# A change to a kernel

A Trainium2 kernel in Tile for eight cores. Each change is traced through the code before it is run; then its result is given, and at the end why.

## The inputs

From the reference program:

~~~python
kernel_name = 'mk_prb_d1_jaxref_r4_582514'
~~~

The reference program's inputs, by name, type and shape, before any split over the cores:

~~~text
L0_attn_x: bfloat16 [4, 1024, 256]
L0_attn_miu_x: bfloat16 [1, 1, 256]
L0_attn_lam: bfloat16 [5, 1, 1, 256]
L0_attn_A: bfloat16 [256, 160]
L0_attn_Bp: bfloat16 [5, 32, 256]
L0_attn_td_miu: bfloat16 [1, 1, 256]
L0_attn_tdA: bfloat16 [256, 64]
L0_attn_tdB: bfloat16 [64, 256]
L0_attn_u: bfloat16 [4, 64]
L0_attn_Wk: bfloat16 [256, 256]
L0_attn_Wv: bfloat16 [256, 256]
L0_attn_Wr: bfloat16 [256, 256]
L0_attn_Wo: bfloat16 [256, 256]
L0_attn_Wg1: bfloat16 [256, 160]
L0_attn_Wg2: bfloat16 [160, 256]
L0_attn_gamma: bfloat16 [256]
L0_attn_beta: bfloat16 [256]
L0_ffn_Wr: bfloat16 [256, 8]
L0_ffn_br: bfloat16 [8]
L0_ffn_W1: bfloat16 [8, 256, 512]
L0_ffn_b1: bfloat16 [8, 512]
L0_ffn_W2: bfloat16 [8, 512, 256]
L0_ffn_b2: bfloat16 [8, 256]
~~~

## The kernel

This version passes the check below. Parts that the changes do not touch are left out, as marked.

~~~python
import numpy as np
import ml_dtypes
from concourse import bass, mybir
from concourse.libnrt import (
    PhysicalAddress,
    get_dma_mask_from_physical,
    logical_to_physical_core_id,
)
BF = mybir.dt.bfloat16
F32 = mybir.dt.float32
U8 = mybir.dt.uint8
AF = mybir.ActivationFunctionType
OP = mybir.AluOpType
AX = mybir.AxisListType
C, H, E, NT = 256, 512, 8, 512
NTYPE = 8
def input_shard_spec():
    return {}
def _consts():
    t = np.arange(128)
    tm = np.zeros((128, NTYPE, 128), np.float32)
    for n, l in enumerate(range(1, 7)):
# ... lines 23 to 49 left out
def kernel(tc, ins, outs):
# ... lines 51 to 53 left out
    def u16(a):
        return np.ascontiguousarray(a).view(np.uint16)
# ... lines 56 to 85 left out
    with sb as P, pq as Q, pf as PF:
        x_own = P.tile([128, 4, C], BF, name="x_own")
        x_l = P.tile([128, 5, C], BF, name="x_l")
        ca = P.tile([128, 168], BF, name="ca")
        cb = P.tile([128, 1760], BF, name="cb")
# ... lines 91 to 97 left out
        def lrows(first, p, s):
            return bass.AP(x2d.tensor, x2d.offset + first * C, [[C, p], [819 * C, s], [1, C]])
# ... lines 100 to 115 left out
        prmA = P.tile([12, 128], BF, name="prmA")
        prmB = P.tile([6, 128], BF, name="prmB")
        a_w = P.tile([128, 2, 160], BF, name="a_w")
        bpz = P.tile([128, 4, C], BF, name="bpz")
        nc.vector.memset(bpz[:].rearrange("p a b -> p (a b)").bitcast(F32), 0.0)
        bp4 = P.tile([32, C], BF, name="bp4")
        def rowsp(ap):
            return ap.rearrange("(a p) -> a p", p=128)
# ... lines 124 to 138 left out
        wr8 = P.tile([128, 2, E], BF, name="wr8")
        nc.sync.dma_start(out=wr8[:], in_=ins["L0_ffn_Wr"][:].rearrange("(k p) n -> p k n", p=128))
        wraw = {}
        def wload(n):
            wraw[n] = P.tile([128, 2, C], BF, name="raw" + n)
            nc.sync.dma_start(
                out=wraw[n][:], in_=ins["L0_attn_" + n][:].rearrange("(k p) n -> p k n", p=128)
            )
        wload("Wk")
        wload("Wv")
        tda = P.tile([128, 2, 64], BF, name="tda")
        nc.sync.dma_start(out=tda[:], in_=ins["L0_attn_tdA"][:].rearrange("(k p) n -> p k n", p=128))
        brb = P.tile([128, E], BF, name="brb")
        nc.sync.dma_start(out=brb[:], in_=ins["L0_ffn_br"][:].unsqueeze(0).to_broadcast([128, E]))
        nc.sync.dma_start(out=cb[:], in_=d_cb[:])
        tdb = P.tile([65, C], BF, name="tdb")
# ... lines 155 to 159 left out
        w1 = P.tile([128, E, 2, H], BF, name="w1")
        w2 = P.tile([128, E, 4, C], BF, name="w2")
        b1f = P.tile([128, E * H], BF, name="b1f")
        b2 = P.tile([8, C], BF, name="b2")
        def w1load(e):
            nc.sync.dma_start(
                out=w1[:, e : e + 2],
                in_=ins["L0_ffn_W1"][e : e + 2].rearrange("e (k p) h -> p e k h", p=128),
            )
        w1load(2)
        w1load(0)
        wg1 = P.tile([128, 2, 160], BF, name="wg1")
        nc.sync.dma_start(out=wg1[:], in_=ins["L0_attn_Wg1"][:].rearrange("(k p) n -> p k n", p=128))
        wg2a = P.tile([128, C], BF, name="wg2a")
        nc.sync.dma_start(out=wg2a[:], in_=ins["L0_attn_Wg2"][0:128, :])
        wg2b = P.tile([32, C], BF, name="wg2b")
# ... lines 176 to 185 left out
        epsr = P.tile([128, 2], F32, name="epsr")
        nc.vector.memset(epsr[:, 0:1], 1e-5)
        nc.vector.memset(epsr[:, 1:2], 4e-5)
        ones = P.tile([128, 128], BF, name="ones")
        nc.vector.memset(ones[:], 1.0)
        zed = P.tile([1, 640], BF, name="zed")
        nc.vector.memset(zed[:], 0.0)
        s0b = P.tile([128, 2, 64], BF, name="s0b")
        nc.vector.memset(s0b[:], 0.0)
        def one():
            return Q.tile([128, 512], F32, name="one", tag="one")
        def fone():
            return PF.tile([128, 512], F32, name="fone", tag="f")
        st = P.tile([128, 9, 6], F32, name="st")
        mv = P.tile([128, 9, 2], F32, name="mv")
        nc.vector.memset(mv[:], 1.0)
        rs = P.tile([128, 9], F32, name="rs")
        rows = [106, 105, 105, 105, 105, 128, 128, 128, 128]
        xn_l = P.tile([128, 5, C], BF, name="xn_l")
        xn_o = P.tile([128, 4, C], BF, name="xn_o")
        def xin(i):
            return x_l[: rows[i], i, :] if i < 5 else x_own[:, i - 5, :]
        def stats(lo, hi):
            for i in range(lo, hi):
                nc.vector.bn_stats(st[: rows[i], i, :], xin(i))
                nc.vector.bn_aggr(mv[: rows[i], i, :], st[: rows[i], i, :])
            nc.scalar.activation(
                rs[:, lo:hi], mv[:, lo:hi, 1], AF.Abs_reciprocal_sqrt, bias=epsr[:, 0:1]
            )
# ... lines 215 to 221 left out
        junk = P.tile([1, 2], F32, name="junk")
        nc.scalar.activation(junk[:, 0:1], rs[0:1, 8:9], AF.Tanh)
        pcA = P.tile([128, 12], F32, name="pcA")
        pcB = P.tile([128, 6], F32, name="pcB")
        pt = PF.tile([128, 64], BF, name="pt", tag="f")
        nc.tensor.transpose(pt[:, 0:12], prmA[:], idt[0:12, 0:12])
        nc.scalar.copy(pcA[:], pt[:, 0:12])
        om = P.tile([128, 2], F32, name="om")
        nc.scalar.activation(om[:], pcA[:, 10:12], AF.Copy, bias=1.0, scale=-1.0)
        a1 = P.tile([128, 2, 160], BF, name="a1")
        a2 = P.tile([128, 2, 160], BF, name="a2")
        for ct in range(2):
# ... lines 234 to 239 left out
        onesr = P.tile([128, 512], BF, name="onesr")
        nc.gpsimd.memset(onesr[:], 1.0)
        hw = P.tile([65, 512], BF, name="hw")
        nc.gpsimd.memset(hw[64:65, :], 1.0)
        kz = P.tile([128, 2, 16, 2, 32], BF, name="kz")
        mlz = P.tile([128, 2, 2, 16, 2, 32], BF, name="mlz")
        ml = P.tile([128, 4, 2, 512], BF, name="ml")
        a_full = P.tile([128, 2, 8, 128], BF, name="a_full")
        a32 = P.tile([128, 2, 8, 32], BF, name="a32")
        nc.gpsimd.memset(kz[:].rearrange("p a k h x -> p (a k h x)").bitcast(F32), 0.0)
        for n in range(2):
            nc.gpsimd.memset(mlz[:, n].rearrange("p a k h x -> p (a k h x)").bitcast(F32), 0.0)
        nc.gpsimd.memset(ml[:, 0:2].rearrange("p a b c -> p (a b c)").bitcast(F32), 0.0)
        nc.gpsimd.memset(a_full[:].rearrange("p a b c -> p (a b c)").bitcast(F32), 0.0)
        nc.gpsimd.memset(a32[:].rearrange("p a b c -> p (a b c)").bitcast(F32), 0.0)
        xrT = P.tile([128, 2, 512], BF, name="xrT")
        t = Q.tile([128, 2, 512], BF, name="tr", tag="one")
        for ct in range(2):
            for i in range(4):
                nc.tensor.transpose(
                    t[:, ct, i * 128 : i * 128 + 128], x_own[:, i, ct * 128 : ct * 128 + 128], idt
                )
        nc.scalar.copy(xrT[:], t[:])
        def wtrans(n, eng):
            t = PF.tile([128, 2, C], BF, name="wt", tag="f")
            for it in range(2):
                for ot in range(2):
                    nc.tensor.transpose(
                        t[:, it, ot * 128 : ot * 128 + 128],
                        wraw[n][:, ot, it * 128 : it * 128 + 128],
                        idt,
                    )
            o = P.tile([128, 2, C], BF, name="T" + n)
            eng(o[:], t[:])
            return o
        wkT = wtrans("Wk", nc.scalar.copy)
        wvT = wtrans("Wv", nc.scalar.copy)
        xlT = P.tile([128, 2, 5, 106], BF, name="xlT")
        for ct in range(2):
            t = Q.tile([128, 5, 106], BF, name="tl", tag="one")
# ... lines 280 to 286 left out
            nc.vector.tensor_tensor(
                xlT[:, ct, :, 0:2],
                xlT[:, ct, :, 0:2],
                dyn[:, 0:10].rearrange("p (s a) -> p s a", a=2),
                OP.mult,
            )
        for i in range(4):
            nc.vector.tensor_scalar(
                xn_o[:, i, :], xin(5 + i), mv[:, 5 + i, 0:1], rs[:, 5 + i : 6 + i], OP.subtract, OP.mult
            )
        xnT = P.tile([128, 2, 514], BF, name="xnT")
        t = Q.tile([128, 2, 512], BF, name="to", tag="one")
        for ct in range(2):
            for i in range(4):
                nc.tensor.transpose(
                    t[:, ct, i * 128 : i * 128 + 128], xn_o[:, i, ct * 128 : ct * 128 + 128], idt
                )
        nc.vector.tensor_copy(xnT[:, 0, 2:514], t[:, 0])
        nc.scalar.copy(xnT[:, 1, 2:514], t[:, 1])
        for ct in range(2):
            nc.vector.tensor_scalar(
                xnT[:, ct, 1:2], xlT[:, ct, 0, 105:106], dyn[:, 10:11], None, OP.mult
            )
        baT = P.tile([128, 2, 512], BF, name="baT", tag="baT")
        nc.vector.tensor_tensor(baT[:], xnT[:, :, 1:513], xnT[:, :, 2:514], OP.subtract)
        hT4 = P.tile([128, 104, 5], BF, name="hT4")
        hTg = P.tile([32, 104, 5], BF, name="hTg")
        za = Q.tile([128, 4, 104], F32, name="za", tag="one")
        zb = Q.tile([128, 104], F32, name="zb", tag="one")
        def zmm(dst, s, j, k):
            ct, second = k // 2, k % 2
            nc.tensor.matmul(
                dst,
                lhsT=(a2 if second else a1)[:, ct, 32 * j : 32 * j + 32],
                rhs=xlT[:, ct, s, 0:104] if second else xlT[:, ct, s, 1:105],
                start=(k == 0),
                stop=(k == 3),
            )
        for j in range(5):
            for k in range(4):
                for s in range(4):
                    p = slice(32 * s, 32 * s + 32)
                    zmm(za[p, j] if j < 4 else zb[p], s, j, k)
        nc.scalar.activation(hT4[:, :, 0:4].rearrange("p q j -> p j q"), za[:], AF.Tanh)
        nc.scalar.activation(hT4[:, :, 4], zb[:], AF.Tanh)
# ... lines 332 to 334 left out
        cs = P.tile([128, 8], F32, name="cs")
        lg = P.tile(B48, F32, name="lgs")
        l2 = P.tile(B48, F32, name="l2")
        mx = P.tile([128, 4], F32, name="mx")
        oh = P.tile(B48, BF, name="oh")
        ol = P.tile(B48, BF, name="ol")
        ex = P.tile(B48, F32, name="ex")
        sm = P.tile([128, 4], F32, name="sm")
        pos = P.tile([128, 4], F32, name="pos")
        rni = P.tile([1, 12], mybir.dt.int32, name="rni")
        o8 = P.tile([8, 512], BF, name="o8")
        pm = P.tile([128, 4, 512], BF, name="pm")
        pmT = P.tile([128, 4, 512], BF, name="pmT")
        xs = P.tile([128, 2, 512], BF, name="xs")
        def route_a():
            t = PF.tile([128, 5, 8], F32, name="lg", tag="f")
# ... lines 351 to 359 left out
            nc.vector.tensor_tensor(
                l2[:], mv[:, 5:9, 0:1].to_broadcast(B48), cs[:].unsqueeze(1).to_broadcast(B48), OP.mult
            )
            nc.vector.tensor_tensor(lg[:], t[:, 0:4], l2[:], OP.subtract)
            nc.vector.tensor_tensor(lg[:], lg[:], rs[:, 5:9].unsqueeze(2).to_broadcast(B48), OP.mult)
            nc.vector.tensor_tensor(lg[:], lg[:], brb[:].unsqueeze(1).to_broadcast(B48), OP.add)
            nc.vector.tensor_reduce(mx[:], lg[:], AX.X, OP.max)
            nc.vector.tensor_tensor(lg[:], lg[:], mx[:].unsqueeze(2).to_broadcast(B48), OP.subtract)
            prib = pri.unsqueeze(1).to_broadcast(B48)
            nc.vector.scalar_tensor_tensor(l2[:], lg[:], 0.0, prib, OP.is_ge, OP.mult)
            nc.vector.tensor_reduce(mx[:], l2[:], AX.X, OP.max)
            mxb = mx[:].unsqueeze(2).to_broadcast(B48)
            nc.vector.tensor_tensor(oh[:], l2[:], mxb, OP.is_equal)
            nc.vector.tensor_tensor(ol[:], prib, mxb, OP.is_lt)
            nc.scalar.activation(ex[:], lg[:], AF.Exp)
        def route_b():
            tp = PF.tile([128, 7, 8], F32, name="tp", tag="f")
# ... lines 377 to 383 left out
            for n, rr in enumerate((ol, oh)):
                for q in range(4):
                    nc.tensor.matmul(
                        tp[:, 4 + n], lhsT=ones[:], rhs=rr[:, q], start=(q == 0), stop=(q == 3)
                    )
            nc.vector.tensor_tensor(l2[:], tp[:, 0:4], oh[:], OP.mult)
            nc.vector.tensor_reduce(pos[:], l2[:], AX.X, OP.add)
            t2 = P.tile([1, 3, 8], F32, name="t2")
            t3 = P.tile([1, 2, 8], F32, name="t3")
            rn = P.tile([1, 10], F32, name="rn")
            nc.vector.tensor_copy(t2[:, 0:2], tp[0:1, 4:6])
            V = nc.vector
            V.tensor_tensor(t2[:, 2], t2[:, 0], t2[:, 1], OP.add)
            V.tensor_scalar(rn[:, 0:4], t2[:, 2, 0:4], 1.0, None, OP.max)
            V.tensor_scalar(rn[:, 4:8], t2[:, 0, 4:8], -1.0, 512.0, OP.mult, OP.add)
            V.tensor_scalar(rn[:, 4:8], rn[:, 4:8], 1.0, None, OP.max)
            V.tensor_scalar(t3[:, 0], t2[:, 2], 0.5, None, OP.is_lt)
            V.tensor_scalar(t3[:, 1], t2[:, 0], 511.5, None, OP.is_lt)
            nc.vector.tensor_reduce(rn[:, 8:10], t3[:], AX.X, OP.add)
            V.tensor_scalar(rn[:, 9:10], rn[:, 9:10], -1.0, None, OP.add)
            V.tensor_copy(rni[:, 0:10], rn[:])
            for i in range(4):
                nc.vector.tensor_scalar(pm[:, i], iot, pos[:, i : i + 1], None, OP.is_equal)
            nc.vector.tensor_reduce(sm[:], ex[:], AX.X, OP.add)
            nc.vector.reciprocal(sm[:], sm[:])
        ORDER = (3, 2, 1, 0, 4, 5, 6, 7)
        base = P.tile([128, 4, C], F32, name="base")
        def ffn():
            t = PF.tile([8, 512], BF, name="tg", tag="f")
            for i in range(4):
                nc.tensor.transpose(t[:, i * 128 : i * 128 + 128], oh[:, i], idt)
            nc.scalar.copy(o8[:], t[:])
            yield
            for ct in range(2):
                t = fone()
                for i in range(4):
# ... lines 420 to 423 left out
                    if i == 1:
                        yield
                nc.scalar.copy(xs[:, ct], t[:])
                yield
            eng = [mybir.EngineType.PE]
            lens = nc.values_load_multi_w_load_instructions(
                rni[0:1, 0:8], eng, min_val=1, max_val=512,
                skip_runtime_bounds_check_because="clamped to 1..512 where they are computed",
            )[1]
            ends = nc.values_load_multi_w_load_instructions(
                rni[0:1, 8:10], eng, min_val=0, max_val=7,
                skip_runtime_bounds_check_because="counts of eight flags of which at least one is 0",
            )[1]
            regs = [nc.tensor.shape_register(e) for e in range(E)]
# ... lines 438 to 442 left out
            def cols(ap, e):
                if e >= 4:
                    ap = bass.AP(ap.tensor, ap.offset + 511, [ap.ap[0], (-1, 512)])
                return ap.shape_from_register(regs[e])
            def chain(ps, terms):
                for e in ORDER:
                    for n, (lhsT, rhs) in enumerate(terms):
                        nc.tensor.matmul(
                            cols(ps, e), lhsT=lhsT(e), rhs=cols(rhs, e),
                            start=(n == 0), stop=(n == len(terms) - 1), skip_group_check=True,
                        )
                    yield
                for col, e in ((0, ends[0]), (511, ends[1])):
                    for n, (lhsT, rhs) in enumerate(terms):
                        nc.tensor.matmul(
                            ps[:, col : col + 1], lhsT=lhsT(e), rhs=rhs[:, col : col + 1],
                            start=(n == 0), stop=(n == len(terms) - 1), skip_group_check=True,
                        )
            def pick(w, e, lo):
                return w[:, bass.ds(e * 1024 + lo, 128)]
            w1f = w1[:].rearrange("p e k h -> p (e k h)")
            w2f = w2[:].rearrange("p e k d -> p (e k d)")
            hs = P.tile([128, 4, 512], BF, name="hs")
            for m in range(4):
                hp = fone()
                o = m * 128
                yield from chain(
                    hp[:],
                    [(lambda e, ct=ct: pick(w1f, e, ct * 512 + o), xs[:, ct]) for ct in range(2)]
                    + [(lambda e: b1f[:, bass.ds(e * 512 + o, 128)], onesr[:])],
                )
                nc.scalar.activation(hs[:, m], hp[:], AF.Relu)
            for m in range(4):
                t = PF.tile([128, 512], BF, name="tgm", tag="f")
                for i in range(4):
                    nc.tensor.transpose(
                        t[:, i * 128 : i * 128 + 128], pm[:, i, m * 128 : m * 128 + 128], idt
                    )
                nc.scalar.copy(pmT[:, m], t[:])
                yield
            ysb = P.tile([128, 2, 512], BF, name="ysb")
            for ct in range(2):
                yp = fone()
                yield from chain(
                    yp[:], [(lambda e, m=m: pick(w2f, e, m * 256 + ct * 128), hs[:, m]) for m in range(4)]
                )
                nc.scalar.copy(ysb[:, ct], yp[:])
                yield
            yss = P.tile([128, 4, C], BF, name="yss")
            t = PF.tile([128, 4, C], BF, name="tys", tag="f")
            for ct in range(2):
                for j in range(4):
                    nc.tensor.transpose(
                        t[:, j, ct * 128 : ct * 128 + 128], ysb[:, ct, j * 128 : j * 128 + 128], idt
                    )
                yield
            nc.scalar.copy(yss[:], t[:])
            yield
            for g in range(2):
                t = fone()
                for i2 in range(2):
                    i = 2 * g + i2
                    dst = t[:, i2 * C : i2 * C + C]
                    nc.tensor.matmul(
                        dst, lhsT=o8[:, i * 128 : i * 128 + 128], rhs=b2[:], start=True, stop=False
                    )
                    for j in range(4):
                        nc.tensor.matmul(
                            dst, lhsT=pmT[:, j, i * 128 : i * 128 + 128], rhs=yss[:, j],
                            start=False, stop=(j == 3),
                        )
                    nc.vector.scalar_tensor_tensor(
                        base[:, i], dst, sm[:, i : i + 1], x_own[:, i], OP.mult, OP.add
                    )
                    yield
        gen = ffn()
        def fill(n):
            for _ in range(n):
                next(gen, None)
        dx = {}
        def mix(s):
            rem = (pid * 2) % 5 + s
            d = P.tile([128, 2, 512], BF, name=f"dx{s}", tag=f"dx{s}")
            for ct in range(2):
                m = one()
                if s < 4:
                    nc.tensor.matmul(
                        m[:],
                        lhsT=bpz[:, s, ct * 128 : ct * 128 + 128],
                        rhs=hT4f[:, bass.ds(rem, 512)],
                        start=True,
                        stop=True,
                    )
                else:
                    nc.tensor.matmul(
                        m[:],
                        lhsT=bp4[:, ct * 128 : ct * 128 + 128],
                        rhs=hTgf[:, bass.ds(rem, 512)],
                        start=True,
                        stop=True,
                    )
                nc.vector.scalar_tensor_tensor(
                    d[:, ct], m[:], pcA[:, 2 * s + ct : 2 * s + ct + 1], baT[:, ct], OP.add, OP.mult
                )
            dx[s] = d
            if s >= 2:
                (nc.vector if s == 4 else nc.gpsimd).tensor_tensor(d[:], d[:], xnT[:, :, 2:514], OP.add)
        def proj(dst, w, lo, n, s):
            mms = [(ct, dx[s][:, ct]) for ct in range(2)]
            if s < 2:
                mms = [(ct, xnT[:, ct, 2:514]) for ct in range(2)] + mms
            for i, (ct, rhs) in enumerate(mms):
                nc.tensor.matmul(
                    dst, lhsT=w[:, ct, lo : lo + n], rhs=rhs, start=(i == 0), stop=(i == len(mms) - 1)
                )
        route_a()
        mix(0)
        t = one()
        proj(t[0:64, :], tda, 0, 64, 0)
        nc.scalar.activation(hw[0:64, :], t[0:64, :], AF.Tanh)
        mix(1)
        wrT = wtrans("Wr", nc.scalar.copy)
        zd = PF.tile([32, 4, 104], F32, name="zd", tag="f")
        zc = PF.tile([32, 104], F32, name="zc", tag="f")
        for j in range(5):
            for k in range(4):
                zmm(zd[:, j] if j < 4 else zc[:], 4, j, k)
        nc.scalar.activation(hTg[:, :, 0:4].rearrange("p q j -> p j q"), zd[:], AF.Tanh)
        nc.scalar.activation(hTg[:, :, 4], zc[:], AF.Tanh)
        w_tok = P.tile([128, 4, C], BF, name="w_tok")
        for g in range(2):
            t = one()
            tv = t[:].rearrange("p (a b) -> p a b", b=C)
            for i in range(2):
                o = (2 * g + i) * 128
                nc.tensor.matmul(tv[:, i], lhsT=hw[:, o : o + 128], rhs=tdb[:], start=True, stop=True)
            (nc.scalar.copy if g else nc.vector.tensor_copy)(w_tok[:, 2 * g : 2 * g + 2], tv)
        eg = P.tile([128, NTYPE, 2, 512], BF, name="eg")
        def decay(g, c):
            for ct in range(2):
                t = one()
                nc.tensor.matmul(
                    t[:],
# ... lines 586 to 596 left out
        ek = P.tile([128, 2, 512], F32, name="ek")
        for ct in range(2):
            t = one()
            nc.tensor.matmul(
                t[:], lhsT=tdb[:, ct * 128 : ct * 128 + 128], rhs=hw[:], start=True, stop=True
            )
            nc.scalar.activation(ek[:, ct], t[:], AF.Exp)
        decay(1, 1)
        mix(2)
        decay(1, 2)
        kT = P.tile([128, 2, 512], BF, name="kT")
        def kproj(ot):
            t = one()
            proj(t[:], wkT, ot * 128, 128, 1)
            nc.vector.scalar_tensor_tensor(kT[:, ot], ek[:, ot], 1.0, t[:], OP.min, OP.mult)
        kproj(0)
        decay(1, 3)
        kproj(1)
        mix(3)
        decay(0, 0)
        pt = PF.tile([128, 64], BF, name="pt2", tag="f")
        nc.tensor.transpose(pt[:, 0:6], prmB[:], idt[0:6, 0:6])
        nc.scalar.copy(pcB[:], pt[:, 0:6])
        route_b()
        for hh in range(2):
            nc.gpsimd.tensor_copy(
                kz[64 * hh : 64 * hh + 64, :, :, hh],
                kT[64 * hh : 64 * hh + 64].rearrange("p a (k x) -> p a k x", x=32),
            )
        decay(0, 1)
        dtot = P.tile([128, 4, 2], F32, name="dtot")
        t = Q.tile([128, 8], F32, name="tt", tag="one")
        for c in range(4):
            for ct in range(2):
# ... lines 631 to 636 left out
                )
        nc.scalar.activation(dtot[:].rearrange("p a b -> p (a b)"), t[:], AF.Exp)
        kh = P.tile([128, 2, 512], BF, name="kh")
        nc.vector.tensor_tensor(kh[:], kT[:], eg[:, 7], OP.mult)
        v = P.tile([128, 4, C], BF, name="v")
        for g in range(2):
            t = one()
            tv = t[:].rearrange("p (a b) -> p a b", b=C)
            for i in range(2):
# ... lines 646 to 653 left out
        rr = P.tile([128, 2, 2, 512], BF, name="rr")
        rT = rr[:, 0]
        for ot in range(2):
            t = one()
            proj(t[:], wrT, ot * 128, 128, 3)
            nc.scalar.copy(rr[:, 0, ot], t[:])
            nc.scalar.activation(rr[:, 1, ot], t[:], AF.Copy, scale=pcB[:, ot : ot + 1])
        khT = P.tile([128, 4, C], BF, name="khT")
        t = Q.tile([128, 4, C], BF, name="tk", tag="one")
        for c in range(4):
            for ct in range(2):
                nc.tensor.transpose(
                    t[:, c, ct * 128 : ct * 128 + 128], kh[:, ct, c * 128 : c * 128 + 128], idt[:]
                )
        nc.scalar.copy(khT[:], t[:])
        fill(10)
        def half(ap, bit, b):
            return ap.rearrange("p a (m z b) -> p (a m) z b", z=2, b=b)[:, :, bit, :]
        def sl(n):
            return n - 2 if n >= 4 else n % 2
        def low(ap, b):
            return ap.rearrange("p a (k m z b) -> p (a k) m z b", k=16, z=2, b=b)[:, :, :, 0]
        def mul(n):
            b = 2 << n
            nc.vector.tensor_tensor(
                half(ml[:, sl(n)], 1, b), half(rT, 1, b), half(eg[:, n], 1, b), OP.mult
            )
            if n >= 4:
                nc.vector.tensor_tensor(
                    half(ml[:, sl(n)], 0, b), half(kT[:], 0, b), half(eg[:, n], 0, b), OP.mult
                )
                return
            for hh, eng in ((0, nc.vector), (1, nc.gpsimd)):
                p = slice(64 * hh, 64 * hh + 64)
                eng.tensor_tensor(
                    mlz[p, n % 2, :, :, hh].rearrange("p a k (m z b) -> p (a k) m z b", z=2, b=b)[:, :, :, 0],
                    low(kT[p], b), low(eg[p, n], b), OP.mult,
                )
        def mask_in(ty, dst, src, n):
            nc.vector.copy_predicated(dst, msk[:, ty].unsqueeze(1).to_broadcast([128, n, 32]), src)
        def blocks():
            for c in range(4):
                for ct in range(2):
                    for b2 in range(2):
                        for b1_ in range(2):
                            o = c * 128 + (2 * b1_ + b2) * 32
                            yield 2 * c + ct, ct, b2, b1_, o
        def scores01():
            sc = [one(), one()]
            for g, ct, b2, b1_, o in blocks():
                nc.tensor.matmul(
                    sc[b1_][64 * b2 : 64 * b2 + 64, g * 64 : g * 64 + 64],
                    lhsT=kz[:, ct, o // 32].rearrange("p h x -> p (h x)"),
                    rhs=rr[:, :, ct, o : o + 32],
                    start=True,
                    stop=True,
                )
            return sc
        def put01(sc):
            for ty in range(2):
                for b1_ in range(2):
                    mask_in(
                        ty,
                        a32[:, b1_],
                        sc[b1_][:].rearrange("p (g t x) -> p g t x", t=2, x=32)[:, :, 1 - ty, :],
                        8,
                    )
        def scores(n):
            sc = one()
            for g, ct, b2, b1_, o in blocks():
                col = (8 * b1_ + g) * 32
                nc.tensor.matmul(
                    sc[64 * b2 : 64 * b2 + 64, col : col + 32],
                    lhsT=mlz[:, n % 2, ct, o // 32].rearrange("p h x -> p (h x)"),
                    rhs=ml[:, n % 2, ct, o : o + 32],
                    start=True,
                    stop=True,
                )
            return sc
        def put(n, sc):
            mask_in(
                2 + n,
                a32[:].rearrange("p a g x -> p (a g) x"),
                sc[:].rearrange("p (g x) -> p g x", x=32),
                16,
            )
        def score6():
            s6 = [one(), one()]
            for c in range(4):
                for ct in range(2):
                    for hh in range(2):
                        mm = ml[64 * hh : 64 * hh + 64, 3, ct]
                        col = (2 * c + ct) * 64
                        nc.tensor.matmul(
                            s6[hh][0:64, col : col + 64],
                            lhsT=mm[:, c * 128 : c * 128 + 64],
                            rhs=mm[:, c * 128 + 64 : c * 128 + 128],
                            start=True,
                            stop=True,
                        )
            for hh in range(2):
                nc.scalar.copy(
                    a_full[0:64, hh, :, 64:128], s6[hh][0:64, :].rearrange("p (a b) -> p a b", b=64)
                )
        def score5():
            s5 = [one(), one()]
            for c in range(4):
                for ct in range(2):
                    for b in range(2):
                        for hh in range(2):
                            mm = ml[64 * hh : 64 * hh + 64, 2, ct]
                            col = (2 * c + ct) * 32
                            o = c * 128 + 64 * b
                            nc.tensor.matmul(
                                s5[hh][64 * b : 64 * b + 32, col : col + 32],
                                lhsT=mm[:, o : o + 32],
                                rhs=mm[:, o + 32 : o + 64],
                                start=True,
                                stop=True,
                            )
            for hh in range(2):
                for b in range(2):
                    nc.scalar.copy(
                        a_full[64 * b : 64 * b + 32, hh, :, 64 * b + 32 : 64 * b + 64],
                        s5[hh][64 * b : 64 * b + 32, 0:256].rearrange("p (a b) -> p a b", b=32),
                    )
        ups = PF.tile([128, 4, 2, 64], F32, name="ups", tag="f")
        for c in range(4):
            for ct in range(2):
                for hh in range(2):
                    ch = ct * 128 + hh * 64
                    nc.tensor.matmul(
                        ups[64 * hh : 64 * hh + 64, c, ct, :],
                        lhsT=khT[:, c, ch : ch + 64],
                        rhs=v[:, c, ch : ch + 64],
                        start=True,
                        stop=True,
                    )
        mul(0)
        s01 = scores01()
        mul(1)
        fill(4)
        s0_ = scores(0)
        put01(s01)
        mul(5)
        fill(3)
        s1_ = scores(1)
        put(0, s0_)
        mul(2)
        fill(3)
        score6()
        mul(4)
        put(1, s1_)
        mul(3)
        s2_ = scores(2)
        fill(3)
        score5()
        sst = P.tile([128, 4, 2, 64], F32, name="sst")
        s_end = P.tile([128, 2, 64], BF, name="s_end")
        nc.vector.tensor_copy(sst[:, 0], ups[:, 0])
        for c in range(1, 4):
            for ct in range(2):
                nc.vector.scalar_tensor_tensor(
                    sst[:, c, ct],
                    sst[:, c - 1, ct],
                    dtot[:, c, ct : ct + 1],
                    ups[:, c, ct],
                    OP.mult,
                    OP.add,
                )
        nc.vector.tensor_copy(s_end[:], sst[:, 3])
        put(2, s2_)
        fill(3)
        s3_ = scores(3)
        put(3, s3_)
        qt = P.tile([128, 2, 512], BF, name="qt")
        nc.gpsimd.tensor_tensor(qt[:], rT, eg[:, 6], OP.mult)
        groups = [list(range(8))]
        land = P.tile([128, 4, 7, C], BF, name="land")
        coll = tc.collective(replica_groups=groups, shared_outs=[s0b[:], land[:]], sems=5)
        cc = coll.__enter__()
        recv, recv2 = cc.sems[0], cc.sems[1:]
        if True:
            for arm in tc.SwitchCoreId([mybir.EngineType.Pool], n=128):
                r = arm.logical % 8
                if r % 2 == 0:
                    dst = logical_to_physical_core_id(arm.logical + 1, arm.node_id_4, trn_type="TRN2")
                    pa = PhysicalAddress.from_phys(dst, node_id=arm.node_id_4)
                    mask = get_dma_mask_from_physical(arm.pa.phys, dst)
                    cc.remote_dma(
                        s0b[:].rearrange("p a b -> p (a b)"),
                        s_end[:].rearrange("p a b -> p (a b)"),
                        remote_sem=recv,
                        pid=pa.pnc,
                        routing_id=pa.rid,
                        dma_engine_mask=mask,
                    )
                else:
                    src = logical_to_physical_core_id(arm.logical - 1, arm.node_id_4, trn_type="TRN2")
                    mask = get_dma_mask_from_physical(src, arm.pa.phys)
                    cc.wait_entry_barrier(synchronizes=[s0b[:]])
                    cc.wait_inc(recv, bin(mask).count("1"), acquire=[s0b[:]])
        woT = wtrans("Wo", nc.vector.tensor_copy)
        for b in range(4):
            for hh in range(2):
                q = 64 * (b % 2) + 32 * hh
                (nc.vector.tensor_copy if hh else nc.scalar.copy)(
                    a_full[32 * b : 32 * b + 32, hh, :, 32 * b : 32 * b + 32],
                    a32[q : q + 32, b // 2],
                )
        fill(3)
        mix(4)
        fill(3)
        hg0 = P.tile([128, 512], BF, name="hg0")
        hg1 = P.tile([32, 512], BF, name="hg1")
        t = one()
        proj(t[:], wg1, 0, 128, 4)
        nc.scalar.activation(hg0[:], t[:], AF.Tanh)
        t = one()
        proj(t[0:32, :], wg1, 128, 32, 4)
        nc.scalar.activation(hg1[:], t[0:32, :], AF.Tanh)
        fill(4)
        gT = P.tile([128, 2, 512], BF, name="gT")
        for ct in range(2):
            t = one()
            nc.tensor.matmul(
                t[:], lhsT=wg2a[:, ct * 128 : ct * 128 + 128], rhs=hg0[:], start=True, stop=False
            )
            nc.tensor.matmul(
                t[:], lhsT=wg2b[:, ct * 128 : ct * 128 + 128], rhs=hg1[:], start=False, stop=True
            )
            nc.scalar.copy(gT[:, ct], t[:])
        fill(4)
        nc.scalar.activation(junk[:, 1:2], epsr[0:1, 0:1], AF.Abs_reciprocal_sqrt)
        dp = P.tile([128, 4, 2], F32, name="dp")
        nc.gpsimd.tensor_copy(dp[:, 1], dtot[:, 0])
        nc.gpsimd.tensor_tensor(dp[:, 2], dp[:, 1], dtot[:, 1], OP.mult)
        nc.gpsimd.tensor_tensor(dp[:, 3], dp[:, 2], dtot[:, 2], OP.mult)
        s_in = P.tile([128, 4, 2, 64], BF, name="s_in")
        s_t = P.tile([128, 3, 2, 64], F32, name="s_t")
        nc.gpsimd.tensor_tensor(
            s_t[:],
            s0b[:].unsqueeze(1).to_broadcast([128, 3, 2, 64]),
            dp[:, 1:4].unsqueeze(3).to_broadcast([128, 3, 2, 64]),
            OP.mult,
        )
        nc.gpsimd.tensor_tensor(s_in[:, 1:4], s_t[:], sst[:, 0:3], OP.add)
        yps = [one(), one()]
        for hh in range(2):
            nc.tensor.matmul(
                yps[hh][:], lhsT=zed[:, 0:128], rhs=zed[:, 128:640], start=True, stop=False,
                skip_group_check=True,
            )
        for c in range(4):
            for ct in range(2):
                col = (2 * c + ct) * 64
                for hh in range(2):
                    ch = ct * 128 + hh * 64
                    nc.tensor.matmul(
                        yps[hh][:, col : col + 64],
                        lhsT=a_full[:, hh, 2 * c + ct, :],
                        rhs=v[:, c, ch : ch + 64],
                        start=False,
                        stop=False,
                        skip_group_check=True,
                    )
        for c in range(4):
            for ct in range(2):
                col = (2 * c + ct) * 64
                for hh in range(2):
                    p = slice(64 * hh, 64 * hh + 64)
                    nc.tensor.matmul(
                        yps[hh][:, col : col + 64],
                        lhsT=qt[p, ct, c * 128 : c * 128 + 128],
                        rhs=s_in[p, c, ct] if c else s0b[p, ct],
                        start=False,
                        stop=True,
                        skip_group_check=True,
                    )
        ys = P.tile([128, 4, 2, 2, 6], F32, name="ys")
        ym = P.tile([128, 4, 2, 2, 2], F32, name="ym")
        yr = P.tile([128, 4, 2, 2], F32, name="yr")
        yb = P.tile([128, 4, 2], F32, name="yb")
        yn = P.tile([128, 4, 2, 2, 64], BF, name="yn", tag="dx0")
        ynT = P.tile([128, 4, 2, 128], BF, name="ynT", tag="dx1")
        yg = P.tile([128, 4, 2, 128], BF, name="yg", tag="baT")
        o_sb = P.tile([128, 4, C], BF, name="o_sb")
        def hcol(c, hh, ct):
            return yps[hh][:, (2 * c + ct) * 64 : (2 * c + ct) * 64 + 64]
        for c in range(4):
            for ct in range(2):
                for hh in range(2):
                    nc.vector.bn_stats(ys[:, c, ct, hh], hcol(c, hh, ct))
                    nc.vector.bn_aggr(ym[:, c, ct, hh], ys[:, c, ct, hh])
            nc.scalar.activation(
                yr[:, c], ym[:, c, :, :, 1], AF.Abs_reciprocal_sqrt, bias=epsr[:, 1:2]
            )
            nc.vector.scalar_tensor_tensor(
                yb[:, c], ym[:, c, :, 1, 0], -1.0, yr[:, c, :, 1], OP.mult, OP.mult
            )
            for ct in range(2):
                nc.vector.tensor_scalar(
                    yn[:, c, ct, 0], hcol(c, 0, ct), ym[:, c, ct, 0, 0:1], yr[:, c, ct, 0:1],
                    OP.subtract, OP.mult,
                )
                nc.scalar.activation(
                    yn[:, c, ct, 1], hcol(c, 1, ct), AF.Identity, bias=yb[:, c, ct : ct + 1],
                    scale=yr[:, c, ct, 1:2],
                )
            fill(4)
            t = Q.tile([128, 2, 128], BF, name="ty", tag="one")
            for ct in range(2):
                nc.tensor.transpose(t[:, ct], yn[:, c, ct].rearrange("p h i -> p (h i)"), idt)
            for ct in range(2):
                nc.scalar.activation(
                    ynT[:, c, ct], t[:, ct], AF.Identity, bias=pcB[:, 4 + ct : 5 + ct],
                    scale=pcB[:, 2 + ct : 3 + ct],
                )
            nc.vector.tensor_tensor(yg[:, c], ynT[:, c], gT[:, :, c * 128 : c * 128 + 128], OP.mult)
        while next(gen, 0) is None:
            pass
        for c in range(4):
            t = Q.tile([128, C], F32, name="wo", tag="one")
            for ct in range(2):
                nc.tensor.matmul(t[:], lhsT=yg[:, c, ct], rhs=woT[:, ct], start=(ct == 0), stop=(ct == 1))
            nc.vector.tensor_tensor(o_sb[:, c], t[:], base[:, c], OP.add)
        outv = outs[0][:].rearrange("b t c -> (b t) c").rearrange("(r i p) c -> i p r c", p=128, i=4)
        for arm in tc.SwitchCoreId([mybir.EngineType.Pool, mybir.EngineType.SP], n=128):
# ... lines 982 to 984 left out
            if r:
                pa = PhysicalAddress.from_phys(root, node_id=arm.node_id_4)
                for i in range(4):
# ... lines 988 to 994 left out
                    )
            else:
                cc.wait_entry_barrier(synchronizes=[land[:]])
                n = 0
# ... lines 999 to 1001 left out
                for i in range(4):
                    nc.sync.dma_start(out=outv[i][:, 0], in_=o_sb[:, i])
                    cc.wait_inc(recv2[i], n, acquire=[land[:, i]])
                    nc.sync.dma_start(out=outv[i][:, 1:8], in_=land[:, i])
        coll.__exit__(None, None, None)
~~~

## The check

Each version is built for the chip and then run in the instruction-level simulator with its race detector on. The run must end, and the outputs must be finite and agree with the reference within bounds. A version can fail by a data race, a semaphore race, a deadlock, NaN or inf, wrong values, a read of memory that it has not written, or a refusal by the build. The simulator fills memory that was never written with NaN and refuses most reads of bytes that still belong to an earlier tile. Tile gives a tile its slot at its first write; tiles of one tag take their slots in the order in which the code first writes them, while other ready work may be reordered; a deadlock over slots is found when the kernel is built. The race detector takes semaphore waits and drains, with what follows from them, as order. Queue order serves between TensorE's matmuls and transposes, except in the row-tile case below; on another engine it does not order a compute instruction's write after an earlier compute instruction's read, whatever the distance. It also counts as data races, when nothing orders them, two engines on one PSUM bank and 32-partition quadrant, reads included; two matmuls from different row tiles of one tiling mode into one bank and quadrant; and two Pool instructions in which different Q7 cores both read or both write the same 16 partitions, the cores being counted from each operand's start partition. A wait on an engine's compute instruction covers its earlier compute instructions. Most reads of SBUF or PSUM bytes last written under another tensor's name are refused, padding included.

## Change 1, to the kernel above

~~~diff
--- before.py
+++ after.py
@@ -478,7 +478,7 @@
                     nc.tensor.transpose(
                         t[:, i * 128 : i * 128 + 128], pm[:, i, m * 128 : m * 128 + 128], idt
                     )
-                nc.scalar.copy(pmT[:, m], t[:])
+                nc.vector.tensor_copy(pmT[:, m], t[:])
                 yield
             ysb = P.tile([128, 2, 512], BF, name="ysb")
             for ct in range(2):
@@ -546,7 +546,7 @@
                 )
             dx[s] = d
             if s >= 2:
-                (nc.vector if s == 4 else nc.gpsimd).tensor_tensor(d[:], d[:], xnT[:, :, 2:514], OP.add)
+                nc.gpsimd.tensor_tensor(d[:], d[:], xnT[:, :, 2:514], OP.add)
         def proj(dst, w, lo, n, s):
             mms = [(ct, dx[s][:, ct]) for ct in range(2)]
             if s < 2:
@@ -683,7 +683,7 @@
                     half(ml[:, sl(n)], 0, b), half(kT[:], 0, b), half(eg[:, n], 0, b), OP.mult
                 )
                 return
-            for hh, eng in ((0, nc.vector), (1, nc.gpsimd)):
+            for hh, eng in ((0, nc.vector), (1, nc.vector if n > 1 else nc.gpsimd)):
                 p = slice(64 * hh, 64 * hh + 64)
                 eng.tensor_tensor(
                     mlz[p, n % 2, :, :, hh].rearrange("p a k (m z b) -> p (a k) m z b", z=2, b=b)[:, :, :, 0],
@@ -792,22 +792,25 @@
         mul(0)
         s01 = scores01()
         mul(1)
+        fill(2)
+        s0_ = scores(0)
+        fill(2)
+        s1_ = scores(1)
+        put01(s01)
+        mul(2)
+        mul(5)
+        put(0, s0_)
         fill(4)
-        s0_ = scores(0)
-        put01(s01)
-        mul(5)
-        fill(3)
-        s1_ = scores(1)
-        put(0, s0_)
-        mul(2)
-        fill(3)
         score6()
+        mul(3)
+        put(1, s1_)
+        s2_ = scores(2)
         mul(4)
-        put(1, s1_)
-        mul(3)
-        s2_ = scores(2)
-        fill(3)
+        fill(4)
+        s3_ = scores(3)
+        put(2, s2_)
         score5()
+        mix(4)
         sst = P.tile([128, 4, 2, 64], F32, name="sst")
         s_end = P.tile([128, 2, 64], BF, name="s_end")
         nc.vector.tensor_copy(sst[:, 0], ups[:, 0])
@@ -822,9 +825,6 @@
                     OP.add,
                 )
         nc.vector.tensor_copy(s_end[:], sst[:, 3])
-        put(2, s2_)
-        fill(3)
-        s3_ = scores(3)
         put(3, s3_)
         qt = P.tile([128, 2, 512], BF, name="qt")
         nc.gpsimd.tensor_tensor(qt[:], rT, eg[:, 6], OP.mult)
@@ -857,13 +857,56 @@
         for b in range(4):
             for hh in range(2):
                 q = 64 * (b % 2) + 32 * hh
-                (nc.vector.tensor_copy if hh else nc.scalar.copy)(
+                (nc.vector.tensor_copy if hh or b % 2 else nc.scalar.copy)(
                     a_full[32 * b : 32 * b + 32, hh, :, 32 * b : 32 * b + 32],
                     a32[q : q + 32, b // 2],
                 )
-        fill(3)
-        mix(4)
-        fill(3)
+        dp = P.tile([128, 4, 2], F32, name="dp")
+        nc.gpsimd.tensor_copy(dp[:, 1], dtot[:, 0])
+        nc.gpsimd.tensor_tensor(dp[:, 2], dp[:, 1], dtot[:, 1], OP.mult)
+        nc.gpsimd.tensor_tensor(dp[:, 3], dp[:, 2], dtot[:, 2], OP.mult)
+        s_in = P.tile([128, 4, 2, 64], BF, name="s_in")
+        s_t = P.tile([128, 3, 2, 64], F32, name="s_t")
+        nc.gpsimd.tensor_tensor(
+            s_t[:],
+            s0b[:].unsqueeze(1).to_broadcast([128, 3, 2, 64]),
+            dp[:, 1:4].unsqueeze(3).to_broadcast([128, 3, 2, 64]),
+            OP.mult,
+        )
+        nc.gpsimd.tensor_tensor(s_in[:, 1:4], s_t[:], sst[:, 0:3], OP.add)
+        fill(5)
+        yps = [one(), one()]
+        for hh in range(2):
+            nc.tensor.matmul(
+                yps[hh][:], lhsT=zed[:, 0:128], rhs=zed[:, 128:640], start=True, stop=False,
+                skip_group_check=True,
+            )
+        for c in range(4):
+            for ct in range(2):
+                col = (2 * c + ct) * 64
+                for hh in range(2):
+                    ch = ct * 128 + hh * 64
+                    nc.tensor.matmul(
+                        yps[hh][:, col : col + 64],
+                        lhsT=a_full[:, hh, 2 * c + ct, :],
+                        rhs=v[:, c, ch : ch + 64],
+                        start=False,
+                        stop=False,
+                        skip_group_check=True,
+                    )
+            for ct in range(2):
+                col = (2 * c + ct) * 64
+                for hh in range(2):
+                    p = slice(64 * hh, 64 * hh + 64)
+                    nc.tensor.matmul(
+                        yps[hh][:, col : col + 64],
+                        lhsT=qt[p, ct, c * 128 : c * 128 + 128],
+                        rhs=s_in[p, c, ct] if c else s0b[p, ct],
+                        start=False,
+                        stop=True,
+                        skip_group_check=True,
+                    )
+        fill(2)
         hg0 = P.tile([128, 512], BF, name="hg0")
         hg1 = P.tile([32, 512], BF, name="hg1")
         t = one()
@@ -884,52 +927,6 @@
             )
             nc.scalar.copy(gT[:, ct], t[:])
         fill(4)
-        nc.scalar.activation(junk[:, 1:2], epsr[0:1, 0:1], AF.Abs_reciprocal_sqrt)
-        dp = P.tile([128, 4, 2], F32, name="dp")
-        nc.gpsimd.tensor_copy(dp[:, 1], dtot[:, 0])
-        nc.gpsimd.tensor_tensor(dp[:, 2], dp[:, 1], dtot[:, 1], OP.mult)
-        nc.gpsimd.tensor_tensor(dp[:, 3], dp[:, 2], dtot[:, 2], OP.mult)
-        s_in = P.tile([128, 4, 2, 64], BF, name="s_in")
-        s_t = P.tile([128, 3, 2, 64], F32, name="s_t")
-        nc.gpsimd.tensor_tensor(
-            s_t[:],
-            s0b[:].unsqueeze(1).to_broadcast([128, 3, 2, 64]),
-            dp[:, 1:4].unsqueeze(3).to_broadcast([128, 3, 2, 64]),
-            OP.mult,
-        )
-        nc.gpsimd.tensor_tensor(s_in[:, 1:4], s_t[:], sst[:, 0:3], OP.add)
-        yps = [one(), one()]
-        for hh in range(2):
-            nc.tensor.matmul(
-                yps[hh][:], lhsT=zed[:, 0:128], rhs=zed[:, 128:640], start=True, stop=False,
-                skip_group_check=True,
-            )
-        for c in range(4):
-            for ct in range(2):
-                col = (2 * c + ct) * 64
-                for hh in range(2):
-                    ch = ct * 128 + hh * 64
-                    nc.tensor.matmul(
-                        yps[hh][:, col : col + 64],
-                        lhsT=a_full[:, hh, 2 * c + ct, :],
-                        rhs=v[:, c, ch : ch + 64],
-                        start=False,
-                        stop=False,
-                        skip_group_check=True,
-                    )
-        for c in range(4):
-            for ct in range(2):
-                col = (2 * c + ct) * 64
-                for hh in range(2):
-                    p = slice(64 * hh, 64 * hh + 64)
-                    nc.tensor.matmul(
-                        yps[hh][:, col : col + 64],
-                        lhsT=qt[p, ct, c * 128 : c * 128 + 128],
-                        rhs=s_in[p, c, ct] if c else s0b[p, ct],
-                        start=False,
-                        stop=True,
-                        skip_group_check=True,
-                    )
         ys = P.tile([128, 4, 2, 2, 6], F32, name="ys")
         ym = P.tile([128, 4, 2, 2, 2], F32, name="ym")
         yr = P.tile([128, 4, 2, 2], F32, name="yr")
@@ -945,12 +942,9 @@
                 for hh in range(2):
                     nc.vector.bn_stats(ys[:, c, ct, hh], hcol(c, hh, ct))
                     nc.vector.bn_aggr(ym[:, c, ct, hh], ys[:, c, ct, hh])
-            nc.scalar.activation(
-                yr[:, c], ym[:, c, :, :, 1], AF.Abs_reciprocal_sqrt, bias=epsr[:, 1:2]
-            )
-            nc.vector.scalar_tensor_tensor(
-                yb[:, c], ym[:, c, :, 1, 0], -1.0, yr[:, c, :, 1], OP.mult, OP.mult
-            )
+            nc.gpsimd.tensor_scalar(yr[:, c], ym[:, c, :, :, 1], 4e-5, -0.5, OP.add, OP.pow)
+            nc.gpsimd.tensor_scalar(yb[:, c], ym[:, c, :, 1, 0], -1.0, None, OP.mult)
+            nc.gpsimd.tensor_tensor(yb[:, c], yb[:, c], yr[:, c, :, 1], OP.mult)
             for ct in range(2):
                 nc.vector.tensor_scalar(
                     yn[:, c, ct, 0], hcol(c, 0, ct), ym[:, c, ct, 0, 0:1], yr[:, c, ct, 0:1],
~~~

### Trace

1. The hunks, in order.
   - pmT evacuation: `nc.scalar.copy` becomes `nc.vector.tensor_copy` (PSUM tag "f" to SBUF).
   - mix: the add for s=4 moves from Vector to Pool.
   - mul: hh=1 runs on Vector for n=2,3, and stays on Pool for n=0,1.
   - scores block: the order of scores, put, mul and fill changes. s1_ and s3_ are formed earlier, and mix(4) moves up. Tags "one" and "f", buffers mlz, ml and a32.
   - put(2) and scores(3) leave their place after s_end.
   - a_full copies: odd b with hh=0 go to Vector. dp, s_t, s_in and yps move up, and the qt matmuls interleave per c.
   - The old dp/yps block and the junk activation go.
   - yr and yb are computed on Pool, with pow.

2. pmT. `nc.vector.tensor_copy(pmT[:, m], t[:])` reads a bf16 PSUM tile and writes bf16 SBUF. The Trainium skill's PSUM page lets VectorE read any dtype there. The pmT readers are the later matmuls with `lhsT=pmT[:, j, ...]`, and Tile follows the new writer. Legal, and the values are unchanged.

3. The mix(4) add. d and xnT are SBUF tiles, so Pool may touch them. Is hTgf ready where mix(4) now stands? hTg is written by the two Tanh activations before w_tok, far earlier; bp4, pcA and baT are also earlier. `dx[4]` is first read in `proj(t[:], wg1, 0, 128, 4)`, still later. baT's tag is reused by yg only after mix(4), as before. This closes.

4. The mlz ring, slot n%2. The new code order is mul(0), mul(1), scores(0), scores(1), mul(2), mul(3), scores(2), scores(3).
   - Slot 0: mul(0) writes, scores(0) reads, mul(2) writes, scores(2) reads.
   - Slot 1: mul(1) writes, scores(1) reads, mul(3) writes, scores(3) reads.
   Does any write precede a pending read? No: scores(0) and scores(1) both come before mul(2) and mul(3). ml rows 0 and 1 follow the same n%2 and the same order. Residue from mul(0) remains when mul(2) writes a different pattern, but the succession per slot is exactly the former one, so each product holds the same data.

5. ml rows 2 and 3. sl(4)=2 and sl(5)=3. mul(5) precedes score6, which reads `ml[..., 3, ct]`; mul(4) precedes score5, which reads `ml[..., 2, ct]`. Order holds.

6. a32. The masked writes run put01, 0, 1, 2, 3, as before. All are Vector copy_predicated on one tile, so Tile keeps the sequence. The a_full copies follow put(3).

7. Slots of tag "one"; the count of buffers is in a left-out line. First writes: s01 (two), s0_, s1_, then put01. Could s1_ wait for a slot that needs s1_? With three slots s1_ waits for put01's release. put01 reads only s01, msk and a32, on Vector, and nothing in it depends on scores(1). mul(2), which needs scores(0) finished, does not gate put01. Later, s6 takes two while s1_ is held; put(1) needs only s1_. s3_ stays held through score5 and mix(4): s5 is released by ACT copies into a_full, the m tiles by Vector, and put(3) needs put(2) only. Each holder's reader is free of later slots, so no cycle forms with as few as three slots. Three are already used by the old code, where yps held two and "ty" one.

8. yps held longer. Two slots are now held across hg0, hg1 and gT, each of which takes one tile at a time and releases it through ACT. That needs three slots in all, the same demand as the ty loop. The yps matmuls for c=0 wait on s0b, and later PE work queues behind them. Is that a cross-core cycle? The even core's send needs s_end, from ups and sst, which is ahead in code; it needs nothing from the odd core's yps. This closes.

9. Tag "f". ups is held from its matmuls to the sst chain; the fills between were 4+3+3+3=13 and are now 2+2+4+4=12. The generator holds one hp at a time, released by the Relu activation or a copy. wtrans("Wo") may fall mid-chain, needing a second slot, and ups has been read by then. The generator's own order is unchanged, and `while next(gen, 0) is None` still drains it before base is read.

10. yps accumulation. The zed matmuls use start=True over each whole bank, 512 columns, then everything runs start=False. Per c, a_full (K=128) and then qt (K=64) add to the same columns: c=0 columns 0 to 127, c=3 columns 384 to 511. Does stop=True at c=0 spoil c=1? The PSUM page says last_mm behaves as flag 0. Row tiles: qt with hh=0 sits at row 0 and writes yps[0], hh=1 at row 64 and writes yps[1], so two row tiles of that mode never meet in a bank. The a_full matmuls use the full row range, another mode. Sums agree up to nothing but order between columns.

11. Moved Pool work. s_t reads s0b after the collective, whose `acquire=[s0b[:]]` still precedes it in code; dp reads dtot, and sst is complete. Pool start partitions: mul(0) and mul(1) start at 64, then the mix(4) add at 0. That add waits on Vector, whose product follows PE matmuls issued after scores(1), which waited on mul(1). qt stood next to start-64 Pool work before as well; it writes other bytes than mlz and depends on no result of mul, so no new overlap arises.

12. a_full copies. For b=1, hh=0, q=64: input partitions 64 to 95, output 32 to 63, 32 lanes, one input, Vector. The two-input quadrant hazard does not apply. The precedence of `hh or b % 2` reads as intended.

13. yr. `OP.add` of 4e-5 and then `OP.pow` of -0.5 gives (var+4e-5)^-0.5, the value of the activation with the `epsr[:, 1:2]` bias. The variance is non-negative, so there is no NaN. ym and yr are fp32 SBUF, [128,2,2]. yb is -mean, then times yr of hh=1: the old product. The in-place Pool multiply has a RAW dependence on the scaling, same start partition 0, and Tile sets the wait. Is pow legal on Pool? The Trainium skill does not say; no line refuses it. The dropped junk write has no reader.

14. Weighing. No step leaves an unordered access, an unwritten read or a slot cycle. The riskiest new access is mul(2)'s overwrite of mlz slot 0, closed by scores(0) standing before it with its dependence tracked; the residual doubt is pow on Pool and the unseen slot counts. The forecast is a pass.

Verdict before the run: it passes the check (chance of passing: 81 in 100).

### Result

The version was refused by the build.

~~~text
AssertionError: tensor_scalar on nc.gpsimd: op0=add and op1=pow must each be one of bypass, add, subtract, mult, max, min, is_equal, is_gt, is_ge, is_le, is_lt, the Pool engine's TENSOR_SCALAR op set (neuron-cc: NCC_IXCG966 "Instruction engine check failed (Pool)"; a bit-vector op pair is a Vector-engine-only form there, NCC_IBIR766). not_equal and the bit-vector ops run on nc.vector.tensor_scalar; divide, pow, mod and abs_max on neither engine's tensor_scalar
~~~

## Trying a fix

The build refuses a `tensor_scalar` on `nc.gpsimd` with op0=add and op1=pow. The only printed line with that pair is `nc.gpsimd.tensor_scalar(yr[:, c], ym[:, c, :, :, 1], 4e-5, -0.5, OP.add, OP.pow)`, which change 1 put in place of the ScalarE activation. Add is in the Pool set that the message lists; pow is not, and the message says that pow is on neither engine's tensor_scalar, so moving the line to Vector cures nothing. The two yb lines use only mult, which is listed. A repair has to supply (variance + 4e-5) to the power -0.5 by a supported form. The activation `AF.Abs_reciprocal_sqrt` with bias `epsr[:, 1:2]`, set to 4e-5, does exactly that and is the form that passed. Only this line goes back; yb stays on Pool and the reordering stays.

~~~diff
--- before.py
+++ after.py
@@ -943,5 +943,7 @@
                     nc.vector.bn_stats(ys[:, c, ct, hh], hcol(c, hh, ct))
                     nc.vector.bn_aggr(ym[:, c, ct, hh], ys[:, c, ct, hh])
-            nc.gpsimd.tensor_scalar(yr[:, c], ym[:, c, :, :, 1], 4e-5, -0.5, OP.add, OP.pow)
+            nc.scalar.activation(
+                yr[:, c], ym[:, c, :, :, 1], AF.Abs_reciprocal_sqrt, bias=epsr[:, 1:2]
+            )
             nc.gpsimd.tensor_scalar(yb[:, c], ym[:, c, :, 1, 0], -1.0, None, OP.mult)
             nc.gpsimd.tensor_tensor(yb[:, c], yb[:, c], yr[:, c, :, 1], OP.mult)
~~~

No pow is left in a printed line, and the two Pool yb operations use mult only. The activation writes yr before Pool, Vector and ScalarE read it, with Tile's waits between them. The refusal may have hidden a later fault: slots of "one" under the new score order, or Pool instructions starting at partition 64 beside those starting at 0, now that mix(4) adds on Pool. The printed orders show no slot cycle, so a pass is more likely than not. Chance of passing: 77 in 100.

The patched version passed the check.

The run confirms that the refusal came from the `yr` line alone and that no second fault lay behind it; the patched version was not run on a chip. The patch cures the fault for the check. It gives up one part of the change, the reciprocal square root on Pool, while yb on Pool, the reordering and the dropped junk activation stay. The printed code shows no other place to mend.

## Why change 1 failed

The deciding rule is the op set that the build enforces for Pool's tensor_scalar, and it comes from the message: both ops of the instruction have to be in the set, so one supported op does not carry the other. Before the change, `AF.Abs_reciprocal_sqrt` with its bias did the addition and the root in one ScalarE activation, and no pow was needed.

On a chip. The build refuses this version, so no program exists and nothing reaches a chip.

The trace in hindsight. Step 13 asked the right question, "Is pow legal on Pool?", then closed it with "no line refuses it". That took silence for permission: the arithmetic was checked, while support for the op on this engine and instruction was assumed. Step 14 kept pow only as residual doubt, ranked mul(2)'s overwrite above it and so forecast a pass. In step 11 the ground that qt "writes other bytes than mlz" is not enough: the check counts the 16 partitions that two Q7 cores both read or both write, and independence from mul's results orders nothing. The pass of the patched version bears out only the conclusion of that step.

In the printed code the `yr` line is the only one that uses `OP.pow`. The other new Pool tensor_scalar takes `OP.mult`, and the kernel took its reciprocal roots by ScalarE activation. Those signs made the line the one to doubt. The patched version's pass bears out the rest of the forecast for the check: the new order of scores, slots and Pool work drew no objection.

To carry over. When a change moves arithmetic to Pool's tensor_scalar, check each of its two ops against that instruction's op set on that engine. `pow` is outside it, and the fact that no line seen so far refuses an op does not show that the op is supported.
